# A change to a kernel

A Trainium2 kernel in raw Bass. Each change is traced through the code before it is run; then its result is given, and at the end why.

## The inputs

From the reference program:

~~~python
kernel_name = 'mk_adaln_d2_jaxref_r8_752cd1'
~~~

The reference program's inputs, by name, type and shape:

~~~text
L0_attn_x: float32 [4, 256, 256]
L0_attn_Wq: float32 [256, 2048]
L0_attn_Wk: float32 [256, 2048]
L0_attn_Wv: float32 [256, 2048]
L0_attn_Wz: float32 [256, 2048]
L0_attn_Wa: float32 [256, 16]
L0_attn_Wb: float32 [256, 16]
L0_attn_conv_q_w: float32 [2048, 4]
L0_attn_conv_k_w: float32 [2048, 4]
L0_attn_conv_v_w: float32 [2048, 4]
L0_attn_norm_w: float32 [2048]
L0_attn_Wout: float32 [2048, 256]
L0_ffn_lut: float32 [16]
L0_ffn_gate_idx: int32 [688, 256]
L0_ffn_up_idx: int32 [688, 256]
L0_ffn_down_idx: int32 [256, 688]
L0_c: float32 [4, 256]
L0_wmod: float32 [256, 1536]
L1_attn_wq_codes: float32 [256, 2048]
L1_attn_wq_scales: float32 [8, 2048]
L1_attn_bq: float32 [2048]
L1_attn_wk_codes: float32 [256, 2048]
L1_attn_wk_scales: float32 [8, 2048]
L1_attn_bk: float32 [2048]
L1_attn_wv_codes: float32 [256, 2048]
L1_attn_wv_scales: float32 [8, 2048]
L1_attn_bv: float32 [2048]
L1_attn_wo_codes: float32 [2048, 256]
L1_attn_wo_scales: float32 [64, 256]
L1_attn_bo: float32 [256]
L1_ffn_norm_w: float32 [256]
L1_ffn_gate_w: float32 [32, 256]
L1_ffn_w13: float32 [32, 256, 256]
L1_ffn_w2: float32 [32, 128, 256]
L1_ffn_shared_gate_w: float32 [256, 128]
L1_ffn_shared_up_w: float32 [256, 128]
L1_ffn_shared_down_w: float32 [128, 256]
L1_c: float32 [4, 256]
L1_wmod: float32 [256, 1536]
~~~

## The kernel

This version passes the check below. Parts that the changes do not touch are left out, as marked.

~~~python
from contextlib import ExitStack
import concourse.bass as bass
from concourse import mybir
ALU = mybir.AluOpType
ACT = mybir.ActivationFunctionType
AX = mybir.AxisListType
F32 = mybir.dt.float32
F32R = mybir.dt.float32r
I32 = mybir.dt.int32
U32 = mybir.dt.uint32
P = 128
B, S, D = 4, 256, 256
T = B * S
KC = D // P
NT = T // P
H, HD, TAPS = 16, 128, 4
PAD = TAPS - 1
BAND = T + B * PAD
INTER, LUT = 688, 16
MT = -(-INTER // P)
# ... lines 21 to 28 stand in the diff
SLOTS = E * CAP
NOWHERE = 1 << 20
RING, WRING = 6, 4
HALF = CAP // 2
QKV = 3 * KC * P
EW = 3 * D
SCALE = float(HD) ** -0.5
# ... lines 36 to 39 left out
M_CW, M_NW, M_WBA, M_BQKV, M_BO, M_RMS, M_GW = 0, 192, 208, 272, 320, 322, 324
# ... lines 41 to 46 left out
def build(nc, a, out, b_rows, code_rows):
    ctx = ExitStack()
    slot_rows = nc.dram_tensor("slot_rows", (SLOTS, ROW), F32, kind="Internal").ap()
    out_rows = nc.dram_tensor("out_rows", (T * TOPK, D), F32, kind="Internal").ap()
    named = {}
    def sg(name):
        name = REUSED.get(name, name)
        if name not in named:
            named[name] = ctx.enter_context(nc.semaphore(name))
        return named[name]
# ... lines 57 to 63 left out
    def at(name, n):
        return sg(name), n + (H if name in REUSED else 0)
    def rows_back(t):
        if t < RING:
            return sg(f"moe_xb{t}"), 16 * (-(-(E - t) // RING) + 1)
        return sg(f"moe_w{t - RING}"), 16 * (E // WRING + 1)
    def sb(name, cols, dt=F32):
        return ctx.enter_context(nc.sbuf_tensor(name, [P, cols], dt))[:, :]
# ... lines 72 to 75 left out
    with ctx:
        psum = ctx.enter_context(nc.psum_tensor("psum", [P, 8 * 512], F32))[:, :]
        def bank(i, n=512):
            return psum[:, i * 512:i * 512 + n]
        x_t, h_t = sb("x_t", KC * T), sb("h_t", KC * T)
# ... lines 81 to 86 stand in the diff
        iota_e, tok_id = cst[:, C_IOTA:C_IOTA + E], cst[:, C_TOK:C_TOK + NT]
        small = sb("small", 680)
        used = [0]
        def few(n):
            v = small[:, used[0]:used[0] + n]
            used[0] += n
            assert used[0] <= 640
            return v
        mod = [few(6 * KC * B), few(6 * KC * B)]
        msgn, mabs = few(6 * KC * B), few(6 * KC * B)
        stat, rstd, neg_half = few(NT), few(NT), few(2 * NT)
        ct = [few(KC * B), few(KC * B)]
        a_tok, a_head = few(H * NT), few(NT)
        ssq_s, rqk0, rqk1 = few(2 * NT), few(2 * NT), few(2 * NT)
# ... lines 101 to 109 stand in the diff
            o, v = base, []
            for n in sizes:
                v.append(of[:, o:o + n])
                o += n
            assert o <= ARENA, o
# ... lines 115 to 134 stand in the diff
        p0, p1 = carve(512, 512, base=10 * T)
        pt_h, pt_l = carve(4 * 512, 4 * 512, base=11 * T, of=arena_r)
        code, scl, w10, w11 = carve(QKV, QKV, QKV, QKV, base=15 * T)
        wqh0, wqh1, wql0, wql1 = carve(QK, QK, QK, QK, base=15 * T + 4 * QKV, of=arena_r)
        (wo_c,) = carve(H * D, base=15 * T + 4 * QKV + 4 * QK)
# ... lines 140 to 143 left out
        (xr, we0, we1, we2, we3) = carve(KC * T, EW, EW, EW, EW, base=5 * T)
        we = [we0, we1, we2, we3]
        moe_tiles = carve(*[2 * ROW] * RING, *[2 * CAP] * 2, *[CAP] * 4, *[2 * D] * RING, T, D, base=10 * T)
# ... lines 147 to 154 stand in the diff
            for n in sizes:
                v.append(G[:, o:o + n])
                o += n
# ... lines 158 to 163 stand in the diff
            return v.rearrange("p (b s) -> p b s", b=B)
        def by_tile(v, n=P):
# ... lines 166 to 170 left out
        def modv(l, w, k, b):
            c = (w * KC + k) * B + b
            return mod[l][:, c:c + 1]
        SA, CA, GA, SB_, CB, GB = range(6)
# ... lines 175 to 185 left out
        def var_pe(pe, tag):
# ... lines 187 to 191 left out
            i.then_inc(norm(tag, "rows")[0], 1)
            pe.wait_ge(*norm(tag, "rows_sb"))
# ... lines 194 to 200 left out
        def square_act(act, tag, src, ready):
            for k in range(KC):
                act.wait_ge(*norm(*ready, k))
                nc.scalar.activation(chunk(ln_sq, k), chunk(src, k), ACT.Square).then_inc(norm(tag, "sq")[0], 1)
# ... lines 205 to 209 left out
        def stat_dve(dve, tag, eps):
            dve.wait_ge(*norm(tag, "rows"))
            nc.vector.tensor_copy(ln_b[0:2 * NT, 0:P], bank(2)[0:2 * NT, 0:P]).then_inc(norm(tag, "rows_sb")[0], 1)
            dve.wait_ge(*norm(tag, "var"))
            nc.vector.tensor_scalar(stat, bank(3)[:, 0:NT], 1.0 / D, eps, ALU.mult, ALU.add).then_inc(norm(tag, "stat")[0], 1)
# ... lines 215 to 242 left out
        def residual_dve(dve, done, l, w, y, k):
            for b in range(B):
# ... lines 245 to 255 stand in the diff
            return psum[:, 4 * 512 + i * P:4 * 512 + i * P + P]
        def s_seam(b):
            return psum[:, 4 * 512 + T + b * PAD:4 * 512 + T + b * PAD + PAD]
        def turns0(eng, turn):
# ... lines 260 to 273 left out
        def since(h, n):
            return not isinstance(h, int) or h >= n
# ... lines 276 to 278 left out
        def _(sp):
            sp.dma_start(ct[0], a["c0"]).then_inc(sg("in_c"), 16)
            sp.dma_start(ct[1], a["c1"]).then_inc(sg("in_c"), 16)
            sp.dma_start(x_t, a["x"]).then_inc(sg("in_x"), 16)
            sp.dma_start(cst, a["cst"]).then_inc(sg("in_cst"), 16)
            sp.dma_start(wmod[0], a["wmod0"]).then_inc(sg("in_wmod0"), 16)
# ... lines 285 to 300 stand in the diff
                sp.dma_start(gate[:, 0:T], b_rows[bass.ds(h, 1), :].broadcast_to([P, T])).then_inc(sg("a0_b"), 16)
                for s in "qk":
                    if since(h, 1):
# ... lines 304 to 306 left out
                    sp.dma_start(sw[s][64:128, :], c_[s][0:64, :]).then_inc(sg("a0_sw_" + s), 16)
# ... lines 308 to 318 stand in the diff
                             nil.unsqueeze(1).broadcast_to([P, T * TOPK // (H * P), D])).then_inc(sg("moe_fill"), 16)
# ... lines 320 to 324 left out
                turn(2 * i + 1, i, 1, True)
# ... lines 326 to 337 stand in the diff
                for g in range(4):
# ... lines 339 to 349 left out
            for e in range(WRING):
                sp.dma_start(we[e], a["w_moe"][e]).then_inc(sg(f"moe_w{e}"), 16)
            sp.wait_ge(sg("attn_out"), 2 * KC)
            sp.dma_start(wsh, a["w_moe"][E]).then_inc(sg("moe_wsh"), 16)
            def load_rows(e):
                sp.dma_start(xb[e % RING].rearrange("p (r c) -> p r c", c=ROW),
                             slot_rows[e * CAP:(e + 1) * CAP, :].rearrange("(r p) c -> p r c", p=P))\
                    .then_inc(sg(f"moe_xb{e % RING}"), 16)
# ... lines 358 to 374 stand in the diff
                sp.wait_ge(*at(f"moe_sc{r}", 32 * (-(-(E - r) // RING))))
            sp.dma_start(over[0:E, :], code_rows[0:E, 0:D]).then_inc(sg("in_over"), 16)
            for t in range(NT):
# ... lines 378 to 387 stand in the diff
                pe.wait_ge(sg("silu_c"), 2)
                pe.wait_ge(sg(f"in_wmod{l}"), 16)
                for f in range(6 * KC):
                    for k in range(KC):
                        i = nc.tensor.matmul(bank(6 + l)[:, f * B:f * B + B],
# ... lines 393 to 425 left out
            def turn(h, hh, par, st):
                def w(j, k):
                    return wh[par][:, (j * KC + k) * P:(j * KC + k) * P + P]
                if 1 in st:
                    pe.wait_ge(sg(f"a0_w{par}"), 16 * (hh + 1))
# ... lines 431 to 434 left out
                    project(slot(0), lambda k: w(0, k), P).then_inc(sg("a0_q"), 1)
# ... lines 436 to 441 left out
                if 3 in st:
# ... lines 443 to 446 left out
                    t.then_inc(sg("a0_gT"), 1)
                if 1 in st:
# ... lines 449 to 453 left out
                    project(slot(1), lambda k: w(1, k), P).then_inc(sg("a0_k"), 1)
                    pe.wait_ge(sg("a0_silu_q"), h + 1)
                    project(slot(0), lambda k: w(2, k), P).then_inc(sg("a0_v"), 1)
                if 2 in st:
                    pe.wait_ge(sg("a0_rope_q"), h)
                    pe.wait_ge(sg("a0_rope_k"), h)
                    if since(h, 2):
                        pe.wait_ge(sg("a0_gT_sb"), h - 1)
# ... lines 462 to 491 left out
                if 2 in st:
# ... lines 493 to 495 left out
                    for i in range(NT):
                        o = slot(1)[:, i * P:i * P + P]
                        m = nc.tensor.matmul(o, A[:, i * P:i * P + P], v_tok[:, i * P:i * P + P], start=True, stop=(i % 2 == 0),
                                             skip_group_check=True)
# ... lines 500 to 506 left out
            pe.wait_ge(sg("a0_gT_sb"), H)
# ... lines 508 to 516 left out
                        between()
# ... lines 518 to 527 stand in the diff
                for o in range(KC):
                    for n in range(2):
                        i = nc.tensor.matmul(bank(4 + 2 * o + n), lut_w[0:r, 2 * UPC + m * D + o * P:2 * UPC + m * D + o * P + P],
                                             hsb[m % 2][0:r, n * 512:n * 512 + 512], start=(m == 0), stop=(m == MT - 1))
                    i.then_inc(sg("f_down"), 1)
            for m in range(MT):
# ... lines 534 to 536 left out
                project(slot(0), lambda k: lut_w[:, k * INTER + m * P:k * INTER + m * P + r], r).then_inc(sg("f_g"), 1)
# ... lines 538 to 553 left out
            def turn1(h, hh, par, st):
# ... lines 555 to 581 left out
                if 1 in st:
# ... lines 583 to 585 left out
                    project_by_halves(slot(0), par, 0).then_inc(sg("a1_q"), 1)
# ... lines 587 to 591 left out
                if 1 in st:
# ... lines 593 to 596 left out
                    project_by_halves(slot(1), par, 1).then_inc(sg("a1_k"), 1)
# ... lines 598 to 663 left out
            def turn_rows(e):
                pe.wait_ge(*at(f"moe_xb{e % RING}", 16 * (e // RING + 1)))
# ... lines 666 to 671 left out
                i.then_inc(sg("moe_T"), 1)
            def up_e(e):
                pe.wait_ge(*at(f"moe_w{e % WRING}", 16 * (e // WRING + 1)))
# ... lines 675 to 683 left out
            def down_e(e):
                pe.wait_ge(*at("moe_act", e + 1))
                if e >= 2:
                    pe.wait_ge(*at(f"moe_eo_{e % 2}", e // 2))
# ... lines 688 to 690 left out
                i.then_inc(sg("moe_down"), 1)
# ... lines 692 to 696 left out
            for e in range(E):
                if e + 2 < E:
                    turn_rows(e + 2)
                if e + 1 < E:
# ... lines 701 to 717 stand in the diff
            for l in range(2):
                nc.scalar.activation(ct[l], ct[l], ACT.Silu).then_inc(sg("silu_c"), 1)
            square_act(act, "n0", ln_c, ("n0", "centred"))
            act.wait_ge(sg("ba_ps"), 1)
            nc.scalar.activation(ba_sb, psum[0:2 * H, 4 * 512:4 * 512 + T], ACT.Copy).then_inc(sg("ba_sb"), 1)
            def turn(h, hh, par, st):
# ... lines 724 to 746 left out
                if 3 in st:
                    act.wait_ge(sg("a0_gT"), h - 1)
                    nc.scalar.activation(G[:, bass.ds((h - 2) * T, T)], psum[:, 4 * 512:4 * 512 + T], ACT.Copy,
                                         scale=par_in[:, bass.ds(M_NW + h - 2, 1)]).then_inc(sg("a0_gT_sb"), 1)
                if 1 in st:
# ... lines 752 to 759 left out
                    if since(h, 2):
                        act.wait_ge(sg("a0_gT"), h - 1)
                    nc.scalar.activation(sz[par], slot(1), ACT.Silu).then_inc(sg("a0_silu_z"), 1)
                    act.wait_ge(sg("a0_ab"), h + 1)
                    nc.scalar.activation(gate, gate, ACT.Tanh, scale=0.5).then_inc(sg("a0_tanh"), 1)
                if 2 in st:
# ... lines 766 to 769 left out
                    for i in range(NT):
                        c = slice(i * P, i * P + P)
                        m = nc.scalar.activation(v_tok[:, c], slot(0)[:, c], ACT.Copy,
                                                 scale=rqk[1 - par][:, NT + i:NT + i + 1])
# ... lines 774 to 777 left out
                    for i in range(NT):
# ... lines 779 to 781 left out
                        m = nc.scalar.activation(junk[:, i * P:i * P + P], slot(1)[:, i * P:i * P + P], ACT.Square, scale=rqk[1 - par][:, i:i + 1],
# ... lines 783 to 788 stand in the diff
            for m in range(MT):
# ... lines 790 to 793 left out
                nc.scalar.activation(gsb[0:r, :], slot(0)[0:r, :], ACT.Silu).then_inc(sg("f_silu"), 1)
            square_act(act, "n2", ln_c, ("n2", "centred"))
            def turn1(h, hh, par, st):
                old = 1 - par
                def expo(b):
# ... lines 799 to 804 left out
                    for i in range(2):
                        e = nc.scalar.activation(prob[b % 2][:, i * S:i * S + S], bank(4 + b % 2)[:, i * S:i * S + S], ACT.Exp,
                                                 bias=nmax[:, 2 * b + i:2 * b + i + 1], scale=SCALE,
# ... lines 808 to 834 left out
                if 1 in st:
                    act.wait_ge(sg("a1_v"), h + 1)
                    nc.scalar.activation(v_h[par], slot(0), ACT.Copy).then_inc(sg("a1_hi"), 1)
            for k in range(KC):
                act.wait_ge(*norm("n2", "out", k))
                nc.scalar.activation(chunk(hh_h, k), chunk(h_t, k), ACT.Copy).then_inc(sg("in_hi"), 1)
# ... lines 841 to 844 left out
            nc.scalar.activation(ex, lg, ACT.Exp).then_inc(sg("moe_exp"), 1)
# ... lines 846 to 850 left out
            nc.scalar.activation(sgs, slot(0), ACT.Silu).then_inc(sg("moe_sh_silu"), 1)
            act.wait_ge(*at("moe_wov_ps", 1))
            nc.scalar.activation(wov_t[0:E, :], psum[0:E, 6 * 512:6 * 512 + T], ACT.Copy).then_inc(sg("moe_wov_sb"), 1)
            def rows_e(e):
                act.wait_ge(*at("moe_T", e + 1))
# ... lines 856 to 865 left out
            for e in range(E):
# ... lines 867 to 870 left out
                if e % 2:
                    act.wait_ge(*at("moe_down", e + 1))
                    if e >= RING:
                        act.wait_ge(*at(f"moe_over{e % 2}", 16 * ((e - RING) // 2 + 1)))
                        act.wait_ge(*at(f"moe_sc{e % RING}", 32 * (e // RING)))
                    nc.scalar.activation(eo[e % RING], bank(7), ACT.Copy).then_inc(sg("moe_eo_1"), 1)
        @block.vector
        def _(dve):
            def modulation(l):
                dve.wait_ge(sg("mod_ps"), l + 1)
                n = KC * B
                done = sg("mod")
                nc.vector.tensor_copy(mod[l], bank(6 + l)[:, 0:6 * n]).then_inc(done, 1)
                dve.wait_ge(done, 4 * l + 1)
# ... lines 885 to 890 left out
                i.then_inc(done, 1)
                dve.wait_ge(done, 4 * l + 2)
# ... lines 893 to 895 left out
                i.then_inc(done, 1)
                dve.wait_ge(done, 4 * l + 3)
# ... lines 898 to 900 left out
                i.then_inc(done, 1)
                dve.wait_ge(done, 4 * l + 4)
            dve.wait_ge(sg("in_x"), 16)
            dve.wait_ge(sg("in_cst"), 16)
            centre_dve(dve, "n0")
# ... lines 906 to 916 stand in the diff
            nc.vector.tensor_copy(a_tok.rearrange("p (h i) -> p h i", i=NT),
# ... lines 918 to 920 left out
            def turn(h, hh, par, st):
                def conv(w, s, dst):
                    dve.wait_ge(sg("a0_tap_" + s), h + 1)
                    for j in range(1, TAPS):
                        if j > 1:
                            dve.wait_ge(sg("a0_conv_" + s), 3 * h + j - 1)
                        nc.vector.scalar_tensor_tensor(by_batch(dst), by_batch(u[s])[:, :, j:j + S],
                                                       par_in[:, bass.ds(M_CW + (w * H + h) * TAPS + j, 1)],
                                                       by_batch(dst), ALU.mult, ALU.add).then_inc(sg("a0_conv_" + s), 1)
# ... lines 930 to 944 stand in the diff
                    dve.wait_ge(sg("a0_tanh"), h)
                    nc.vector.scalar_tensor_tensor(by_tile(gm[:, 0:T]), by_tile(gate[:, 0:T]), 1.0, over_tiles(mask, NT),
                                                   ALU.add, ALU.mult)
                    nc.vector.scalar_tensor_tensor(seams(gm), seams(gate), 1.0, over_tiles(seam, B), ALU.add, ALU.mult)\
# ... lines 949 to 951 left out
                if 2 in st:
                    dve.wait_ge(sg("a0_ssqT"), h)
                    if since(h, 2):
# ... lines 955 to 961 stand in the diff
                    dve.wait_ge(sg("a0_gm"), h)
                    if since(h, 2):
                        dve.wait_ge(sg("a0_o"), h - 1)
                    nc.vector.tensor_tensor(A, psum[:, 4 * 512:4 * 512 + BAND], gm, ALU.mult).then_inc(sg("a0_A"), 1)
# ... lines 966 to 972 stand in the diff
                    nc.vector.tensor_copy(rows_sb[0:2 * NT, :], bank(7)[0:2 * NT, 0:P]).then_inc(sg("a0_rows_sb"), 1)
# ... lines 974 to 989 left out
            nc.vector.tensor_reduce(stat, ss_all.rearrange("p (h i) -> p i h", i=NT), AX.X, ALU.add).then_inc(sg("rms_sum"), 1)
# ... lines 991 to 1005 stand in the diff
                    dve.wait_ge(sg("rms_sb"), 1)
                nc.vector.tensor_tensor(chunk(ln_c, k), slot(k), rb, ALU.mult).then_inc(sg("y"), 1)
                dve.wait_ge(sg("y"), k + 1)
                residual_dve(dve, "x_new", 0, GA, ln_c, k)
            dve.wait_ge(sg("x_new"), KC)
            layer_norm_dve(dve, "n1", 0, SB_, CB)
            for m in range(MT):
# ... lines 1013 to 1017 left out
                nc.vector.tensor_tensor(hsb[m % 2][0:r, :], slot(1)[0:r, :], gsb[0:r, :], ALU.mult).then_inc(sg("f_h"), 1)
# ... lines 1019 to 1027 left out
            def turn1(h, hh, par, st):
                old = 1 - par
                def peak(b):
# ... lines 1031 to 1033 left out
                    nc.vector.tensor_reduce(m, by_tile(bank(4 + b % 2), S), AX.X, ALU.max).then_inc(sg("a1_max"), 1)
# ... lines 1035 to 1079 left out
                if 2 in st:
                    dve.wait_ge(sg("a1_o"), h)
                    nc.vector.tensor_scalar(G[:, bass.ds((h - 1) * T, T)], slot(1), par_in[:, bass.ds(M_BQKV + 2 * H + h - 1, 1)],
                                            None, ALU.add).then_inc(sg("a1_o_sb"), 1)
# ... lines 1084 to 1100 left out
            def done(ins):
# ... lines 1102 to 1104 left out
            v3 = {"lg": by_tile(lg, E), "ex": by_tile(ex, E), "mk": by_tile(mk, E), "rank": by_tile(rank, E),
                  "val": by_tile(val, E)}
# ... lines 1107 to 1115 left out
            nc.vector.tensor_tensor(v3["lg"], by_tile(bank(4, NT * E), E), over_cols(mx, E), ALU.subtract)\
                .then_inc(sg("moe_shifted"), 1)
            dve.wait_ge(*at("moe_exp", 1))
            done(nc.vector.tensor_reduce(sm, v3["ex"], AX.X, ALU.add))
            done(nc.vector.reciprocal(sm, sm))
            done(nc.vector.tensor_tensor(v3["ex"], v3["ex"], over_cols(sm, E), ALU.mult))
# ... lines 1122 to 1131 left out
            nc.vector.tensor_reduce(v3["mk"], eq4.rearrange("p j t e -> p t e j"), AX.X, ALU.add).then_inc(sg("moe_mask"), 1)
# ... lines 1133 to 1135 left out
            done(nc.vector.tensor_reduce(v3["rank"], prod4.rearrange("p j t e -> p t e j"), AX.X, ALU.add))
            nc.vector.tensor_tensor(by_tile(xt.bitcast(I32), ROW)[:, :, D:ROW], v3["rank"], over_cols(tok4, E), ALU.add)\
# ... lines 1138 to 1143 left out
            done(nc.vector.tensor_tensor(v3["ex"], v3["ex"], over_cols(sm, E), ALU.mult))
            dve.wait_ge(*at("moe_count", 1))
            count = bank(5, NT * E)
            done(nc.vector.tensor_tensor(v3["val"], by_tile(count, E), far[:, 0:E].unsqueeze(1).broadcast_to([P, NT, E]), ALU.add))
# ... lines 1148 to 1151 left out
            nc.vector.tensor_copy(slot_i.bitcast(I32), slot_f).then_inc(sg("moe_slot"), 1)
            nc.vector.scalar_tensor_tensor(far, count, float(CAP), ex, ALU.is_ge, ALU.mult).then_inc(sg("moe_wov"), 1)
            dve.wait_ge(*at("moe_sh_up", 2))
            dve.wait_ge(*at("moe_sh_silu", 1))
            nc.vector.tensor_tensor(aas, slot(1), sgs, ALU.mult).then_inc(sg("moe_sh_act"), 1)
# ... lines 1157 to 1162 stand in the diff
                    dve.wait_ge(*at("moe_up_1", e - 1))
                nc.vector.tensor_copy(xT[1], bank(1)).then_inc(sg("moe_xT_1"), 1)
            def act_e(e):
                dve.wait_ge(*at("moe_up_1", e + 1))
                dve.wait_ge(*at("moe_silu", e + 1))
                if e >= 2:
# ... lines 1169 to 1177 stand in the diff
                    act_e(e + 1)
                if e % 2 == 0:
                    dve.wait_ge(*at("moe_down", e + 1))
                    if e >= RING:
# ... lines 1182 to 1201 stand in the diff
            nc.gpsimd.memset(nil, 0.0)
# ... lines 1203 to 1214 stand in the diff
            i = nc.gpsimd.memset(rows_sb, 0.0)
            i.then_inc(sg("pool_set"), 1)
            pool.wait_ge(sg("a_sb"), 1)
            pool.wait_ge(sg("in_cst"), 16)
            def turn(h, hh, par, st):
                def blocks(t):
# ... lines 1221 to 1239 stand in the diff
                    nc.gpsimd.tensor_tensor(seams(gate), by_batch(gate[:, 0:T])[:, :, P:P + PAD],
                                            over_cols(a_head.rearrange("p (b j) -> p b j", j=2)[:, :, 0], PAD),
                                            ALU.mult).then_inc(sg("a0_ab_seam"), 1)
                    pool.wait_ge(sg("a0_ab_seam"), h + 1)
                    nc.gpsimd.tensor_tensor(blocks(gate), blocks(gate), over_cols(a_head, P), ALU.mult).then_inc(sg("a0_ab"), 1)
# ... lines 1245 to 1250 left out
                if 1 in st:
                    for j, s in enumerate("qk"):
                        pool.wait_ge(sg("a0_conv_" + s), 3 * h + 3)
                        if since(h, 1):
                            pool.wait_ge(sg("a0_S"), h)
                        nc.gpsimd.tensor_tensor(by_batch(rot[s]), by_batch(c_[s]), over_tiles(cos_t, B), ALU.mult)\
                            .then_inc(sg("a0_rc_" + s), 1)
# ... lines 1258 to 1269 stand in the diff
                if since(h, 2):
# ... lines 1271 to 1292 left out
            for t in range(NT):
                pool.wait_ge(*at("moe_xt", t // 2 + 1))
                for j in range(TOPK):
                    nc.gpsimd.indirect_dma_start(
# ... lines 1297 to 1307 stand in the diff
    import numpy as np
    import concourse.bacc as _bacc
    from concourse.bass_utils import run_bass_kernel_spmd as _run
    x = {k: np.asarray(v) for k, v in inputs.items()}
    def rows(w):
# ... lines 1313 to 1329 left out
    idx = np.zeros((P, LUTC), np.int32)
# ... lines 1331 to 1367 left out
    code_rows = nc.dram_tensor("code_rows", (NE, T), F32, kind="Internal").ap()
# ... lines 1369 to 1372 left out
~~~

## The check

Each version is built for the chip and then run in the instruction-level simulator with its race detector on. The run must end, and the outputs must be finite and agree with the reference within bounds. A version can fail by a data race, a semaphore race, a deadlock, NaN or inf, wrong values, a read of memory that it has not written, or a refusal by the build. The simulator fills memory that was never written with NaN and refuses most reads of bytes that still belong to an earlier tile.

## Change 1, to the kernel above

~~~diff
--- before.py
+++ after.py
@@ -21,8 +21,10 @@
 UPC = KC * INTER
 LUTC = 2 * UPC + MT * D
 LW = LUTC // H
-LTURN = LUT // 2
 LPRE, LPOST = 2 * LW, 6 * LW
+LC = 336
+LCH = -(-LUTC // LC)
+PAIRS = LUT // 2
 E, TOPK, CAP = 32, 4, 256
 NE = E + 1
 ROW = D + E
@@ -81,6 +83,7 @@
         cst, par_in = sb("cst", C_ALL), sb("par_in", M_ALL)
         lut_w, lut_w_r = twice("lut_w", LUTC)
         nowhere, nil = sb("nowhere", ROW), sb("nil", D)
+        lut_idx = lut_w.bitcast(I32)
         ident, ones, inv_d = cst[:, C_ID:C_ID + P], cst[:, C_ONE:C_ONE + P], cst[:, C_INV:C_INV + P]
         strict, mask, seam = cst[:, C_STRICT:C_STRICT + P], cst[:, C_MASK:C_MASK + P], cst[:, C_SEAM:C_SEAM + PAD]
         cos_t, sin_t = cst[:, C_COS:C_COS + S], cst[:, C_SIN:C_SIN + S]
@@ -101,9 +104,9 @@
         rqk = [rqk0, rqk1]
         ss_all = few(H * NT)
         nmax, rsum, rinv = few(8), few(8), few(8)
-        lut = few(LUT)
+        lut, lut_step = few(LUT), few(PAIRS)
         tok4 = few(NT)
-        ARENA = 25408
+        ARENA = 24832
         arena, arena_r = twice("arena", ARENA)
         G, halves = twice("G", H * T)
         def carve(*sizes, base=0, of=arena):
@@ -115,20 +118,18 @@
             return v
         UW = B * (S + PAD)
         (uq, uk, uv, cq, ck, cv0, cv1, swq, swk, qr, kr, sqq, sqk, sz0, sz1, gate, gm, A, v_tok, junk,
-         wh0, wh1, lidx, lt_all, lacc, rows_sb) = carve(
+         rows_sb, wh0, wh1) = carve(
             UW, UW, UW, T, T, T, T, T, T, T, T, T, T, T, T, BAND, BAND, BAND, T, T,
-            4 * KC * P, 4 * KC * P, LW, LTURN * LW, LW, P)
+            P, 4 * KC * P, 4 * KC * P)
         u, c_ = {"q": uq, "k": uk, "v": uv}, {"q": cq, "k": ck}
         sw, rot, sqr = {"q": swq, "k": swk}, {"q": qr, "k": kr}, {"q": sqq, "k": sqk}
         cv, sz, wh = [cv0, cv1], [sz0, sz1], [wh0, wh1]
-        lt = [lt_all[:, j * LW:j * LW + LW] for j in range(LTURN)]
-        lidx_i = lidx.bitcast(I32)
         wmod = [G[:, 0:KC * 6 * D], G[:, KC * 6 * D:2 * KC * 6 * D]]
         ba_sb = G[0:2 * H, 2 * KC * 6 * D:2 * KC * 6 * D + T]
-        (pre_idx, pre_tmp) = carve(LPRE, LUT * LPRE, base=5 * T)
-        ln_c, ln_sq, ln_b, rb, gsb, hsb0, hsb1, post_idx, post_tmp = carve(KC * T, KC * T, T, T, T, T, T, LPOST, 4 * LPOST)
-        post = [post_tmp[:, j * LPOST:j * LPOST + LPOST] for j in range(4)]
-        (wout,) = carve(H * D, base=ARENA - P - (LTURN + 2) * LW - 8 * KC * P)
+        ln_c, ln_sq, ln_b, rb, gsb, hsb0, hsb1, lv0, lv1, lb0, lb1 = carve(
+            KC * T, KC * T, T, T, T, T, T, (PAIRS - 1) * LC, (PAIRS - 1) * LC, LC, LC)
+        lut_v, lut_b0 = [lv0, lv1], [lb0.bitcast(I32), lb1.bitcast(I32)]
+        (wout,) = carve(H * D, base=ARENA - 56 - H * D)
         hsb = [hsb0, hsb1]
         QK = 2 * KC * P
         (qh0, qh1, ql0, ql1, k_h, k_l, vh0, vh1, vl0, vl1) = carve(*[T] * 10, of=arena_r)
@@ -147,8 +148,8 @@
         xb, moe_tiles = moe_tiles[:RING], moe_tiles[RING:]
         xT, sgl, aa, eo = moe_tiles[0:2], moe_tiles[2:4], moe_tiles[4:6], moe_tiles[6:6 + RING]
         wov_t, over = moe_tiles[6 + RING:]
-        (eqall, prod, lg, ex, mk, rank, val, far, m8, mi, mif, slot_f, slot_i, w4, mx, sm) = carve(
-            TOPK * NT * E, TOPK * NT * E, *[NT * E] * 6, NT * 8, NT * 8, NT * 8, NT * TOPK, NT * TOPK, NT * TOPK, NT, NT,
+        (eqall, prod, lg, ex, mk, rank, val, far, m8, mi, mif, slot_f, slot_i, w4, place, mx, sm) = carve(
+            TOPK * NT * E, TOPK * NT * E, *[NT * E] * 6, NT * 8, NT * 8, NT * 8, NT * TOPK, NT * TOPK, NT * TOPK, 2 * E, NT, NT,
             base=10 * T + RING * 2 * ROW + 4 * CAP + 4 * CAP + RING * 2 * D + T + D)
         def carve_g(o, *sizes):
             v = []
@@ -158,6 +159,7 @@
             assert o <= H * T
             return v
         wsh, sgs, aas, y0, xt, o4 = carve_g(0, EW, T, T, KC * T, NT * ROW, NT * TOPK * D)
+        (diag2,) = carve_g(EW, 2 * T)
         def chunk(t, k):
             return t[:, k * T:(k + 1) * T]
         def by_batch(v):
@@ -245,11 +247,10 @@
                 c = slice(k * T + b * S, k * T + b * S + S)
                 i = nc.vector.scalar_tensor_tensor(x_t[:, c], y[:, c], modv(l, w, k, b), x_t[:, c], ALU.mult, ALU.add)
             i.then_inc(sg(done), 1)
-        def post_sum(eng, ops, j, done, c):
-            tail = lut_w[:, LUTC - LPOST:LUTC][:, c]
-            if j > 1:
-                eng.wait_ge(sg(done), j - 1)
-            ops.tensor_tensor(tail, post[0][:, c] if j == 1 else tail, post[j % 4][:, c], ALU.add).then_inc(sg(done), 1)
+        def lut_cols(c):
+            return c * LC, min(LC, LUTC - c * LC)
+        def lut_bit(k, n):
+            return psum[:, 6 * 512 + (k - 1) * LC:6 * 512 + (k - 1) * LC + n].bitcast(I32)
         def slot(i):
             return psum[:, i * T:i * T + T]
         def s_block(i):
@@ -285,16 +286,15 @@
             sp.dma_start(wmod[1], a["wmod1"]).then_inc(sg("in_wmod1"), 16)
             sp.dma_start(par_in, a["par_in"]).then_inc(sg("in_par"), 16)
             sp.dma_start(lut, a["lut"].broadcast_to([P, LUT])).then_inc(sg("in_lut"), 16)
-            sp.dma_start(pre_idx.bitcast(I32), a["idx_pre"]).then_inc(sg("in_idx"), 16)
-            sp.dma_start(lidx_i, a["idx"][0]).then_inc(sg("a0_idx"), 16)
             for par in range(2):
                 sp.dma_start(wh[par], a["w_qkvz"][par]).then_inc(sg(f"a0_w{par}"), 16)
+            sp.dma_start(lut_idx[:, 0:LPRE], a["idx_pre"]).then_inc(sg("in_idx"), 16)
+            sp.dma_start(lut_idx[:, LPRE:LUTC - LPOST].rearrange("p (h c) -> p h c", c=LW),
+                         a["idx"].rearrange("h p c -> p h c")).then_inc(sg("in_idx"), 16)
+            sp.dma_start(lut_idx[:, LUTC - LPOST:LUTC], a["idx_post"]).then_inc(sg("in_idx"), 16)
             sp.wait_ge(sg("ba_sb"), 1)
             sp.dma_start(b_rows, ba_sb[0:H, :]).then_inc(sg("b_rows"), 16)
             sp.wait_ge(sg("b_rows"), 16)
-            def lut_out(h, hh):
-                sp.wait_ge(sg("a0_lut_add"), LTURN * (h + 1))
-                sp.dma_start(lut_w[:, bass.ds(LPRE + hh * LW, LW)], lacc).then_inc(sg("a0_lut_out"), 16)
             def turn(h, hh, par, ahead):
                 if since(h, 1):
                     sp.wait_ge(sg("a0_gm"), h)
@@ -308,11 +308,6 @@
                 if ahead:
                     sp.wait_ge(sg("a0_z"), h + 1)
                     sp.dma_start(wh[par], a["w_qkvz"][h + 2]).then_inc(sg(f"a0_w{par}"), 16)
-                if par == 1:
-                    lut_out(h, hh)
-                    if ahead:
-                        sp.wait_ge(sg("a0_lut_tmp"), LTURN * (h + 1))
-                        sp.dma_start(lidx_i, a["idx"][hh + 1]).then_inc(sg("a0_idx"), 16)
                 sp.dma_start(slot_rows.rearrange("(h p r) c -> h p r c", h=H, p=P)[h],
                              nowhere.unsqueeze(1).broadcast_to([P, SLOTS // (H * P), ROW])).then_inc(sg("moe_fill"), 16)
                 sp.dma_start(out_rows.rearrange("(h p r) c -> h p r c", h=H, p=P)[h],
@@ -326,12 +321,8 @@
             turn(H - 2, H // 2 - 1, 0, False)
             turn(H - 1, H // 2 - 1, 1, False)
             sp.wait_ge(sg("a0_z"), H)
-            sp.wait_ge(sg("a0_lut_out"), 16 * (H // 2))
             sp.dma_start(wout, a["w_out"]).then_inc(sg("in_wout"), 16)
-            sp.wait_ge(sg("a0_gT_sb"), H)
-            sp.dma_start(post_idx.bitcast(I32), a["idx_post"]).then_inc(sg("in_idx"), 16)
-            sp.wait_ge(sg("lut_post_dve"), LUT - 1)
-            sp.wait_ge(sg("lut_post_pool"), LUT - 1)
+            sp.wait_ge(sg("lut_done"), LCH)
             sp.wait_ge(sg("attn_out"), KC)
             def load1(h):
                 sp.dma_start(code, a["qkv_codes"][h]).then_inc(sg("a1_code"), 16)
@@ -358,17 +349,19 @@
             sp.wait_ge(*at("moe_in", 16 * NT * TOPK))
             for e in range(RING):
                 load_rows(e)
-            for e in range(E):
-                sp.wait_ge(*at(f"moe_eo_{e % 2}", e // 2 + 1))
-                if e >= 2:
-                    sp.wait_ge(*at(f"moe_over{e % 2}", 16 * (e // 2)))
-                sp.dma_start(code_rows[e:e + 1, 0:D], eo[e % RING][P - 1:P, D:2 * D]).then_inc(sg(f"moe_over{e % 2}"), 16)
-                if e + WRING < E:
-                    sp.wait_ge(*at("moe_down", e + 1))
-                    sp.dma_start(we[e % WRING], a["w_moe"][e + WRING]).then_inc(sg(f"moe_w{e % WRING}"), 16)
-                if e >= 2 and e - 2 + RING < E:
-                    sp.wait_ge(*at(f"moe_sc{(e - 2) % RING}", 32 * ((e - 2) // RING + 1)))
-                    load_rows(e - 2 + RING)
+            for e in range(-2, E):
+                if 0 <= e + 2 < E - RING:
+                    sp.wait_ge(*at("moe_T", e + 3))
+                    sp.wait_ge(*at("moe_place", e + 3))
+                    load_rows(e + 2 + RING)
+                if e >= 0:
+                    if e + WRING < E:
+                        sp.wait_ge(*at("moe_down", e + 1))
+                        sp.dma_start(we[e % WRING], a["w_moe"][e + WRING]).then_inc(sg(f"moe_w{e % WRING}"), 16)
+                    if e >= 2:
+                        sp.wait_ge(*at(f"moe_over{e % 2}", 16 * (e // 2)))
+                    sp.wait_ge(*at(f"moe_eo_{e % 2}", e // 2 + 1))
+                    sp.dma_start(code_rows[e:e + 1, 0:D], eo[e % RING][P - 1:P, D:2 * D]).then_inc(sg(f"moe_over{e % 2}"), 16)
             for r in range(2):
                 sp.wait_ge(*at(f"moe_over{r}", 16 * (E // 2)))
             for r in range(RING):
@@ -378,10 +371,11 @@
                 sp.dma_start(o4[:, t * TOPK * D:(t + 1) * TOPK * D],
                              out_rows[t * P * TOPK:(t + 1) * P * TOPK, :].rearrange("(p j) c -> p (j c)", j=TOPK))\
                     .then_inc(rows_back(t)[0], 16)
-            for k in range(KC):
-                sp.wait_ge(sg("y_out"), k + 1)
-                sp.dma_start(out[:, k * T:(k + 1) * T], chunk(x_t, k)).then_inc(sg("out_written"), 16)
-            sp.wait_ge(sg("out_written"), 16 * KC)
+            for b in range(B):
+                sp.wait_ge(sg("y_out"), KC * (b + 1))
+                sp.dma_start(out.rearrange("p (k s) -> p k s", k=KC)[:, :, b * S:b * S + S],
+                             x_t.rearrange("p (k s) -> p k s", k=KC)[:, :, b * S:b * S + S]).then_inc(sg("out_written"), 16)
+            sp.wait_ge(sg("out_written"), 16 * B)
         @block.tensor
         def _(pe):
             def modulation(l):
@@ -518,10 +512,7 @@
             out_project(wout, lambda: spread_pe(pe, "r0"))
             layer_norm_pe(pe, "n1", 0)
             pe.wait_ge(*norm("n1", "out"))
-            pe.wait_ge(sg("lut_pre"), LUT - 1)
-            pe.wait_ge(sg("a0_lut_out"), 16 * (H // 2))
-            pe.wait_ge(sg("lut_post_dve"), LUT - 1)
-            pe.wait_ge(sg("lut_post_pool"), LUT - 1)
+            pe.wait_ge(sg("lut_done"), LCH)
             def down(m):
                 r = min(P, INTER - m * P)
                 pe.wait_ge(sg("f_h"), m + 1)
@@ -701,17 +692,23 @@
                     up_e(e + 1)
                 down_e(e)
             pe.wait_ge(sg("in_over"), 16)
-            for m in range(KC):
-                for n in range(2):
-                    nc.tensor.matmul(bank(2 * m + n), over[0:E, m * P:m * P + P], wov_t[0:E, n * 512:n * 512 + 512],
+            pe.wait_ge(*at("moe_diag", 1))
+            for b in range(B):
+                for m in range(KC):
+                    nc.tensor.matmul(bank(KC * b + m, S), over[0:E, m * P:m * P + P], wov_t[0:E, b * S:b * S + S],
                                      start=True, stop=False, skip_group_check=True)
             for t in range(NT):
-                pe.wait_ge(*at("moe_sum", TOPK * (t + 1)))
-                for m in range(KC):
-                    i = nc.tensor.matmul(psum[:, m * T + t * P:m * T + t * P + P],
-                                         o4[:, t * TOPK * D + m * P:t * TOPK * D + m * P + P], ident,
-                                         start=False, stop=(t % 4 == 3), skip_group_check=True)
-            i.then_inc(sg("moe_routed"), 1)
+                pe.wait_ge(*rows_back(t))
+                for j in (2, 3, 0):
+                    if j == 0:
+                        pe.wait_ge(*at("moe_sum", 2 * (t + 1)))
+                    for m in range(KC):
+                        o = (t * TOPK + j) * D + m * P
+                        i = nc.tensor.matmul(bank(KC * (t // 2) + m)[:, (t % 2) * P:(t % 2) * P + P], o4[:, o:o + P],
+                                             diag2[:, (2 * t + j - 2) * P:(2 * t + j - 1) * P] if j else ident,
+                                             start=False, stop=(j == 0), skip_group_check=True)
+                if t % 2:
+                    i.then_inc(sg("moe_routed"), 1)
         @block.scalar
         def _(act):
             act.wait_ge(sg("in_c"), 32)
@@ -783,6 +780,18 @@
                                                  accum_out=ss_all[:, bass.ds((h - 1) * NT + i, 1)])
                     m.then_inc(sg("a0_sqo"), 1)
             turns0(act, turn)
+            for c in range(LCH):
+                o, n = lut_cols(c)
+                act.wait_ge(sg("lut_b0"), c + 1)
+                if c >= 2:
+                    act.wait_ge(sg("lut_done"), c - 1)
+                for p in range(1, PAIRS):
+                    i = nc.scalar.activation(lut_v[c % 2][:, (p - 1) * LC:(p - 1) * LC + n], lut_b0[c % 2][:, 0:n], ACT.Identity,
+                                             bias=lut[:, 2 * p:2 * p + 1], scale=lut_step[:, p:p + 1])
+                i.then_inc(sg("lut_v"), 1)
+                act.wait_ge(sg("lut_bits"), c + 1)
+                nc.scalar.activation(lut_w[:, o:o + n], lut_b0[c % 2][:, 0:n], ACT.Identity, bias=lut[:, 0:1],
+                                     scale=lut_step[:, 0:1]).then_inc(sg("lut_v0"), 1)
             act.wait_ge(*norm("r0", "spread"))
             nc.scalar.activation(rb, psum[:, 4 * 512:4 * 512 + T], ACT.Copy).then_inc(sg("rms_sb"), 1)
             square_act(act, "n1", ln_c, ("n1", "centred"))
@@ -906,11 +915,6 @@
             modulation(0)
             stat_dve(dve, "n0", 1e-5)
             diag_dve(dve, "n0")
-            dve.wait_ge(sg("in_lut"), 16)
-            dve.wait_ge(sg("in_idx"), 16)
-            for j in range(LUT):
-                nc.vector.tensor_scalar(pre_tmp[:, j * LPRE:j * LPRE + LPRE], pre_idx.bitcast(I32), float(j), lut[:, j:j + 1],
-                                        ALU.is_equal, ALU.mult).then_inc(sg("lut_tmp"), 1)
             modulate_dve(dve, "n0", 0, SA, CA)
             modulation(1)
             dve.wait_ge(sg("ba_ps"), 2)
@@ -930,15 +934,6 @@
                 def rope(s):
                     dve.wait_ge(sg("a0_rs_" + s), h + 1)
                     nc.vector.tensor_tensor(rot[s], rot[s], sw[s], ALU.add).then_inc(sg("a0_rope_" + s), 1)
-                def look(js):
-                    for j in js:
-                        if j == 0 and par == 0:
-                            dve.wait_ge(sg("a0_idx"), 16 * (hh + 1))
-                        if j == 0 and since(h, 1):
-                            dve.wait_ge(sg("a0_lut_add"), LTURN * h)
-                        n = par * LTURN + j
-                        nc.vector.tensor_scalar(lt[j], lidx_i, float(n), lut[:, n:n + 1], ALU.is_equal, ALU.mult)\
-                            .then_inc(sg("a0_lut_tmp"), 1)
                 def seams(t):
                     return t[:, T:BAND].rearrange("p (b j) -> p b j", j=PAD)
                 if 2 in st:
@@ -955,7 +950,6 @@
                         dve.wait_ge(sg("a0_rqk"), h - 1)
                     nc.vector.tensor_scalar(ssq_s, bank(7)[:, P:P + 2 * NT], 1e-24, None, ALU.max).then_inc(sg("a0_ssq_s"), 1)
                 if 1 in st:
-                    look(range(0, LTURN // 2))
                     conv(1, "k", ck)
                 if 2 in st:
                     dve.wait_ge(sg("a0_S"), h)
@@ -966,7 +960,6 @@
                 if 1 in st:
                     conv(2, "v", cv[par])
                     rope("q")
-                    look(range(LTURN // 2, LTURN))
                     dve.wait_ge(sg("a0_ssq"), h + 1)
                     if since(h, 1):
                         dve.wait_ge(sg("a0_ssqT"), h)
@@ -991,15 +984,40 @@
             dve.wait_ge(sg("rms_sum"), 1)
             nc.vector.tensor_scalar(stat, stat, 1.0 / (H * HD), 1e-6, ALU.mult, ALU.add).then_inc(norm("r0", "stat")[0], 1)
             diag_dve(dve, "r0")
-            dve.wait_ge(sg("in_idx"), 32)
-            for j in range(LUT):
-                if j >= len(post):
-                    dve.wait_ge(sg("lut_post_pool"), max(1, j - len(post)))
-                nc.vector.tensor_scalar(post[j % 4], post_idx.bitcast(I32), float(j), lut[:, j:j + 1],
-                                        ALU.is_equal, ALU.mult).then_inc(sg("lut_tmp"), 1)
-                if j:
-                    dve.wait_ge(sg("lut_tmp"), LUT + j + 1)
-                    post_sum(dve, nc.vector, j, "lut_post_dve", slice(0, LPOST // 2))
+            dve.wait_ge(sg("in_lut"), 16)
+            dve.wait_ge(sg("in_idx"), 48)
+            lut2 = lut.rearrange("p (j i) -> p j i", i=2)
+            nc.vector.tensor_tensor(lut_step, lut2[:, :, 1], lut2[:, :, 0], ALU.subtract)
+            def low_bit(c):
+                o, n = lut_cols(c)
+                if c >= 2:
+                    dve.wait_ge(sg("lut_v0"), c - 1)
+                nc.vector.tensor_scalar(lut_b0[c % 2][:, 0:n], lut_idx[:, o:o + n], 1, None, ALU.bitwise_and)\
+                    .then_inc(sg("lut_b0"), 1)
+            dve.wait_ge(sg("a0_gT"), H)
+            low_bit(0)
+            for c in range(LCH):
+                o, n = lut_cols(c)
+                if c + 1 < LCH:
+                    low_bit(c + 1)
+                if c:
+                    dve.wait_ge(sg("lut_done"), c)
+                for k in range(1, 4):
+                    i = nc.vector.tensor_scalar(lut_bit(k, n), lut_idx[:, o:o + n], 1 << k, None, ALU.bitwise_and)
+                i.then_inc(sg("lut_bits"), 1)
+                dve.wait_ge(sg("lut_bits"), c + 1)
+                dve.wait_ge(sg("lut_v"), c + 1)
+                def v(p):
+                    return lut_v[c % 2][:, (p - 1) * LC:(p - 1) * LC + n] if p else lut_w[:, o:o + n]
+                for k in range(1, 4):
+                    for p in range(PAIRS - (1 << k), -1, -(1 << k)):
+                        if k == 1 and p == 0:
+                            dve.wait_ge(sg("lut_v0"), c + 1)
+                        i = nc.vector.copy_predicated(v(p), lut_bit(k, n), v(p + (1 << (k - 1))))
+                    if k < 3:
+                        i.then_inc(sg("lut_sel"), 1)
+                        dve.wait_ge(sg("lut_sel"), 2 * c + k)
+                i.then_inc(sg("lut_done"), 1)
             for k in range(KC):
                 dve.wait_ge(sg("attn_out"), k + 1)
                 if k == 0:
@@ -1157,6 +1175,10 @@
             for k in range(KC):
                 dve.wait_ge(*at("moe_sh_down", k + 1))
                 nc.vector.tensor_tensor(chunk(y0, k), slot(k), chunk(h_t, k), ALU.add).then_inc(sg("moe_y0"), 1)
+            def place_e(e):
+                dve.wait_ge(*at(f"moe_xb{e % RING}", 16 * (e // RING + 1)))
+                nc.vector.tensor_copy(place.bitcast(I32)[:, 2 * e:2 * e + 2],
+                                      xb[e % RING].bitcast(I32).rearrange("p (r c) -> p r c", c=ROW)[:, :, D + e]).then_inc(sg("moe_place"), 1)
             def rows_e(e):
                 dve.wait_ge(*at("moe_T", e + 1))
                 if e >= 2:
@@ -1169,9 +1191,13 @@
                     dve.wait_ge(*at("moe_down", e - 1))
                 nc.vector.tensor_tensor(aa[e % 2], bank(3 + 2 * (e % 2))[:, 0:CAP], sgl[e % 2], ALU.mult)\
                     .then_inc(sg("moe_act"), 1)
+            place_e(0)
             rows_e(1)
+            place_e(1)
             act_e(0)
             for e in range(E):
+                if e + 2 < E:
+                    place_e(e + 2)
                 if e % 2 and e + 2 < E:
                     rows_e(e + 2)
                 if e + 1 < E:
@@ -1182,20 +1208,32 @@
                         dve.wait_ge(*at(f"moe_over{e % 2}", 16 * ((e - RING) // 2 + 1)))
                         dve.wait_ge(*at(f"moe_sc{e % RING}", 32 * (e // RING)))
                     nc.vector.tensor_copy(eo[e % RING], bank(6)).then_inc(sg("moe_eo_0"), 1)
+            def last_e(b):
+                dve.wait_ge(*at("moe_routed", b + 1))
+                for k in range(KC):
+                    c = slice(k * T + b * S, k * T + b * S + S)
+                    nc.vector.tensor_tensor(ln_c[:, c], bank(KC * b + k, S), y0[:, c], ALU.add).then_inc(sg("y"), 1)
+                for k in range(KC):
+                    c = slice(k * T + b * S, k * T + b * S + S)
+                    dve.wait_ge(sg("y"), 2 * KC + b * KC + k + 1)
+                    nc.vector.scalar_tensor_tensor(x_t[:, c], ln_c[:, c], modv(1, GB, k, b), x_t[:, c], ALU.mult, ALU.add)\
+                        .then_inc(sg("y_out"), 1)
+            for t in range(NT):
+                for j in range(2):
+                    i = nc.vector.tensor_scalar(diag2[:, (2 * t + j) * P:(2 * t + j + 1) * P], ident,
+                                                w4[:, t * TOPK + 2 + j:t * TOPK + 3 + j], None, ALU.mult)
+            i.then_inc(sg("moe_diag"), 1)
             for t in range(NT):
                 rows = o4[:, t * TOPK * D:(t + 1) * TOPK * D]
                 dve.wait_ge(*rows_back(t))
                 nc.vector.tensor_scalar(rows[:, 0:D], rows[:, 0:D], w4[:, t * TOPK:t * TOPK + 1], None, ALU.mult)\
                     .then_inc(sg("moe_sum"), 1)
-                for j in range(1, TOPK):
-                    dve.wait_ge(*at("moe_sum", TOPK * t + j))
-                    nc.vector.scalar_tensor_tensor(rows[:, 0:D], rows[:, j * D:(j + 1) * D], w4[:, t * TOPK + j:t * TOPK + j + 1],
-                                                   rows[:, 0:D], ALU.mult, ALU.add).then_inc(sg("moe_sum"), 1)
-            dve.wait_ge(*at("moe_routed", 1))
-            for k in range(KC):
-                nc.vector.tensor_tensor(chunk(ln_c, k), slot(k), chunk(y0, k), ALU.add).then_inc(sg("y"), 1)
-                dve.wait_ge(sg("y"), 2 * KC + k + 1)
-                residual_dve(dve, "y_out", 1, GB, ln_c, k)
+                dve.wait_ge(*at("moe_sum", 2 * t + 1))
+                nc.vector.scalar_tensor_tensor(rows[:, 0:D], rows[:, D:2 * D], w4[:, t * TOPK + 1:t * TOPK + 2],
+                                               rows[:, 0:D], ALU.mult, ALU.add).then_inc(sg("moe_sum"), 1)
+                if t % 2 and t > 1:
+                    last_e(t // 2 - 1)
+            last_e(B - 1)
         @block.gpsimd
         def _(pool):
             nc.gpsimd.memset(neg_half, -0.5).then_inc(sg("pool_set"), 1)
@@ -1203,12 +1241,6 @@
             nc.gpsimd.memset(nowhere.bitcast(I32), NOWHERE).then_inc(sg("pool_fill"), 1)
             pool.wait_ge(sg("pool_set"), 1)
             rstd_pool(pool, "n0")
-            for j in range(1, LUT):
-                pool.wait_ge(sg("lut_tmp"), j + 1)
-                if j > 1:
-                    pool.wait_ge(sg("lut_pre"), j - 1)
-                nc.gpsimd.tensor_tensor(lut_w[:, 0:LPRE], pre_tmp[:, 0:LPRE] if j == 1 else lut_w[:, 0:LPRE],
-                                        pre_tmp[:, j * LPRE:j * LPRE + LPRE], ALU.add).then_inc(sg("lut_pre"), 1)
             pool.wait_ge(*norm("n0", "out"))
             for s in "qkv":
                 nc.gpsimd.memset(by_batch(u[s])[:, :, 0:PAD], 0.0)
@@ -1221,19 +1253,9 @@
                     return by_tile(t[:, 0:T])
                 def seams(t):
                     return t[:, T:BAND].rearrange("p (b j) -> p b j", j=PAD)
-                def add(js):
-                    for j in js:
-                        if j == 0 and par == 0:
-                            continue
-                        pool.wait_ge(sg("a0_lut_tmp"), LTURN * h + j + 1)
-                        if j == 1 and par == 0:
-                            if since(h, 1):
-                                pool.wait_ge(sg("a0_lut_out"), 16 * hh)
-                            nc.gpsimd.tensor_tensor(lacc, lt[0], lt[1], ALU.add).then_inc(sg("a0_lut_add"), 2)
-                        else:
-                            pool.wait_ge(sg("a0_lut_add"), LTURN * h + j)
-                            nc.gpsimd.tensor_tensor(lacc, lacc, lt[j], ALU.add).then_inc(sg("a0_lut_add"), 1)
-                if 1 in st:
+                if 1 in st:
+                    if since(h, 1):
+                        pool.wait_ge(sg("a0_ab"), h)
                     nc.gpsimd.tensor_copy(a_head, a_tok[:, bass.ds(h * NT, NT)]).then_inc(sg("a0_a"), 1)
                     pool.wait_ge(sg("a0_a"), h + 1)
                     pool.wait_ge(sg("a0_b"), 16 * (h + 1))
@@ -1258,12 +1280,8 @@
                         pool.wait_ge(sg("a0_sw_" + s), 32 * (h + 1))
                         nc.gpsimd.tensor_tensor(by_batch(sw[s]), by_batch(sw[s]), over_tiles(sin_t, B), ALU.mult)\
                             .then_inc(sg("a0_rs_" + s), 1)
-                        add(range(j * LTURN // 2, (j + 1) * LTURN // 2))
             turns0(pool, turn)
             rstd_pool(pool, "r0")
-            for j in range(1, LUT):
-                pool.wait_ge(sg("lut_tmp"), LUT + j + 1)
-                post_sum(pool, nc.gpsimd, j, "lut_post_pool", slice(LPOST // 2, LPOST))
             rstd_pool(pool, "n1")
             def weights(h, par):
                 pool.wait_ge(sg("a1_code"), 80 * (h + 1))
@@ -1297,11 +1315,12 @@
                         slot_rows, bass.IndirectOffsetOnAxis(slot_i.bitcast(I32)[:, j * NT + t:j * NT + t + 1], 0),
                         xt[:, t * ROW:(t + 1) * ROW], None, bounds_check=SLOTS - 1, oob_is_err=False).then_inc(sg("moe_in"), 16)
             for e in range(E):
+                pool.wait_ge(*at("moe_place", e + 1))
                 pool.wait_ge(*at(f"moe_eo_{e % 2}", e // 2 + 1))
                 for r in range(2):
-                    c = r * ROW + D + e
+                    c = 2 * e + r
                     nc.gpsimd.indirect_dma_start(
-                        out_rows, bass.IndirectOffsetOnAxis(xb[e % RING].bitcast(I32)[:, c:c + 1], 0),
+                        out_rows, bass.IndirectOffsetOnAxis(place.bitcast(I32)[:, c:c + 1], 0),
                         eo[e % RING][:, r * D:(r + 1) * D], None, bounds_check=T * TOPK - 1, oob_is_err=False)\
                         .then_inc(sg(f"moe_sc{e % RING}"), 16)
 def kernel(**inputs):
~~~

### Trace

1. The diff by hunk.
 - Constants: LTURN goes; LC=336, LCH, PAIRS=8 come.
 - `lut_idx` is an int32 view of `lut_w`; `lut_step` joins `small`; ARENA becomes 24832.
 - Carves: `rows_sb` and `wh` move, `lv0/lv1/lb0/lb1` replace the post buffers, `wout` rebased, `place` and `diag2` added.
 - `lut_cols`, `lut_bit` (PSUM banks 6 and 7) replace `post_sum`.
 - SP: index DMAs into `lut_w`; lookup DMAs removed; expert loop reordered; output stored by batch.
 - PE: waits `lut_done`; routed sum per batch with `diag2`.
 - ACT: new loop (`lut_v`, `lut_v0`). DVE: lookup by selects; `place_e`, `last_e`, `moe_diag`. Pool: adds removed, `a0_ab` wait added, scatter reads `place`.

2. Space. In `small`: 96+96+32+16+128+8+48+128+24 = 576, then `lut` 16, `lut_step` 8, `tok4` 8 gives 608, under 640. First arena carve: 3*1036+12*1024+3*1036+2*1024 = 20552, `rows_sb` to 20680, `wh` to 22728. `wout` starts at 24832-56-4096 = 20680, just past `rows_sb`, and ends at 24776. The LN carve: 9216, two of 2352 to 13920, two of 336 to 14592. MoE tiles end at 20096; the next carve adds 3952, ending at 24048. The layer 1 carve ends at 15360+3072+2048+4096 = 24576. All asserts hold, and the arena shrinks.

3. Index coverage. LUTC = 2752+1536 = 4288, LW=268, LPRE=536, LPOST=1608. The middle is 2144 = 8*268, matching the eight `a["idx"][hh]` the old loop loaded. Three DMAs of 16 on `in_idx`, and DVE waits `sg("in_idx"), 48`, the full total. LCH = 13; chunk 12 starts at 4032 with n=256. Every column is loaded before it is read.

4. Lookup arithmetic. `v(p)` starts as lut[2p] + b0*(lut[2p+1]-lut[2p]). k=1: p = 6,4,2,0 takes p+1. k=2: p = 4,0 takes p+2. k=3: p = 0 takes p+4. That selects lut[b0+2b1+4b2+8b3]. The masks hold 2, 4 or 8, nonzero when set. The difference form costs one rounding. Values are right.

5. Does anything overwrite index bits too early? `v(0)` is `lut_w[:, o:o+n]`, the indices themselves. ACT writes it after `act.wait_ge(sg("lut_bits"), c + 1)`, incremented on the last of three mask instructions; `low_bit(c)` ran earlier in that same FIFO. Closed by that wait.

6. Lookup rings. Trip c=0: DVE does `low_bit(0)`, `low_bit(1)`, masks, `lut_bits`=1, and waits `lut_v`>=1. ACT waits `lut_b0`>=1, writes seven slots, then slot 0. c=2: ACT reuses `lut_v[0]` after `lut_done`>=1, so chunk 0 is finished. `low_bit(2)`, issued in trip 1, waits `lut_v0`>=1, ACT's last read of `lut_b0[0]`. Masks wait `lut_done`>=c. c=12: no further `low_bit`; `lut_done` reaches 13. No wait needs a later step of its own producer: `lut_v0` for c needs only `lut_bits` c+1, already issued before DVE waits on it. No cycle.

7. Same-engine reads after writes. The Trainium skill's VectorE page says the drain does not make a same-engine read safe. Masks to selects: `dve.wait_ge(sg("lut_bits"), c + 1)`. Between select levels: `lut_sel` at 2c+1 and 2c+2. Within a level the destinations and sources are disjoint pairs. `lut_step` is read by ACT alone; it has no increment, but the next DVE instruction carrying one is `low_bit(0)` on the strict FIFO, after an intervening wait on `a0_gT`, and ACT waits `lut_b0`>=1. ACT's `lut` read follows DVE's `in_lut` wait by the same chain.

8. Are the lookup buffers still live? Columns 9216 to 14592 cover the end of `swk`, then `qr`, `kr`, `sqq`, `sqk`, `sz0` and the first 220 of `sz1`. DVE waits `a0_gT`>=H first. ACT itself reuses `sz[par]` after `a0_gT` h-1, so that count stands for the last use of a head's `sz`; the other buffers feed work upstream of the same transpose. The consuming lines of `sz` are left out, so this rests on that printed guard.

9. PSUM. Masks sit at 6*512 to 6*512+1008, banks 6 and 7, int32, four bytes, legal for a VectorE write; the middle mask crosses a bank line. The seam scores (bank 6) and the sums (bank 7) precede `a0_gT`=H. Afterwards, until its `lut_done` wait, PE uses slots 0 and 1 (banks 0 to 3) and the spread in banks 4 and 5. Each select has one PSUM input, the mask. No collision shows.

10. Removed work in the layer 0 turns. Pool loses its waits on DVE. `a_head` is rewritten after the new `pool.wait_ge(sg("a0_ab"), h)`. `gate` is safe through `a0_gm` on SP then `a0_b`. `rot` keeps `a0_S`. SP drops `a0_lut_out` before `wout`, whose target now holds only `wh`; `a0_z`=H guards it. Semaphores: eight names leave, eight come.

11. Expert rings. SP at e=-2 waits `moe_T`>=1 and `moe_place`>=1, then loads rows 6 into `xb[0]`. At e=23 it loads 31. PE's transposes and `place_e` are the readers that remain in print, since Pool now reads `place[2e+r]`. `place_e(6)` runs in DVE trip 4 and needs a load SP issued at e=-2. In general DVE trip k needs SP trip k-6, which waits at most on transpose and place k-3; the trip before it waits on eo k-7. No cycle. Each `moe_xb` load follows both consumers of the former one. `eo` reuse still waits `moe_over` and `moe_sc`. Pool's next scatter on one semaphore follows `moe_eo`, which followed 32*(e//RING). The int copies stay below 2^24, NOWHERE = 2^20 included.

12. Final sum. `diag2` is G columns 768 to 2816, exactly `sgs` and `aas`; DVE already waited `moe_sh_down` for KC and is `sgs`'s reader. Tile index ends at 15, column 2048. PE waits `moe_diag`, and `in_over`, which follows all eo reads of banks 6 and 7. Each bank 2b+m gets one `start=True`, covering 256 columns; t lands in bank 2(t//2)+m, half t%2, with `start=False`, so bits are set and it adds. j=2,3 use w4 columns 2 and 3; j=0 waits `moe_sum`>=2(t+1) for terms 0 and 1. DVE writes only rows 0:D while PE reads 2D:4D.

13. Tail order. `moe_routed` is t//2+1. `last_e(0)` is at t=3, when sums 1 to 4 needed by t=0,1 are issued; last is `last_e(3)`. PE writes other banks while DVE reads 2b and 2b+1. `y` waits 4+2b+k+1, matching two increments per batch on the old base of four. SP waits `y_out` 2(b+1) and stores that batch; `out_written` ends at 64.

14. Operand legality. `bitwise_and` keeps int32 on both sides with an integer immediate. ACT takes an int32 input with per-partition bias and scale, within what the ScalarE page allows for pointers. The Trainium skill does not say which dtype a predicate must have; int32 is the integer form here. This is a residual risk only.

15. Weighing. No step leaves a fault. The riskiest new access is ACT's in-place write over the indices in `lut_w`, closed by `act.wait_ge(sg("lut_bits"), c + 1)`; next is the scratch over `sz`, closed by `dve.wait_ge(sg("a0_gT"), H)`. The forecast is that the version passes.

Verdict before the run: it passes the check (chance of passing: 83 in 100).

### Result

The version passed the check. It also gave the right result on a Trainium2 chip.

## Why change 1 passed

A near version failed with a data race:

~~~text
PsumBankConflict: PSUM bank conflict (core 0): DVE READ(psum) and the earlier PE WRITE(psum) both use PSUM bank 0, partitions 0-31, and nothing orders them: the earlier instruction is PE instruction #3802 and engine DVE is only synchronized with PE instructions through #3793.
Prior Instruction I-2590 :  PE Matmult out=[dt.float32@psum_set+384:[[4096, 128], [1, 128]]] in=[dt.float32@G_set+1664:[[16384, 128], [1, 128]], dt.float32@G_set+11008:[[16384, 128], [1, 128]]] start_tensor_calc=False stop_tensor_calc=False tile_size=(128, 128) tile_position=(0, 0) 
[cut]
~~~

From that version to this one:

~~~diff
--- before.py
+++ after.py
@@ -694,7 +694,7 @@
             pe.wait_ge(sg("in_over"), 16)
             pe.wait_ge(*at("moe_diag", 1))
-            for m in range(KC):
-                for n in range(2):
-                    nc.tensor.matmul(bank(2 * m + n), over[0:E, m * P:m * P + P], wov_t[0:E, n * 512:n * 512 + 512],
+            for b in range(B):
+                for m in range(KC):
+                    nc.tensor.matmul(bank(KC * b + m, S), over[0:E, m * P:m * P + P], wov_t[0:E, b * S:b * S + S],
                                      start=True, stop=False, skip_group_check=True)
             for t in range(NT):
@@ -705,5 +705,5 @@
                     for m in range(KC):
                         o = (t * TOPK + j) * D + m * P
-                        i = nc.tensor.matmul(psum[:, m * T + t * P:m * T + t * P + P], o4[:, o:o + P],
+                        i = nc.tensor.matmul(bank(KC * (t // 2) + m)[:, (t % 2) * P:(t % 2) * P + P], o4[:, o:o + P],
                                              diag2[:, (2 * t + j - 2) * P:(2 * t + j - 1) * P] if j else ident,
                                              start=False, stop=(j == 0), skip_group_check=True)
@@ -1213,5 +1213,5 @@
                 for k in range(KC):
                     c = slice(k * T + b * S, k * T + b * S + S)
-                    nc.vector.tensor_tensor(ln_c[:, c], psum[:, c], y0[:, c], ALU.add).then_inc(sg("y"), 1)
+                    nc.vector.tensor_tensor(ln_c[:, c], bank(KC * b + k, S), y0[:, c], ALU.add).then_inc(sg("y"), 1)
                 for k in range(KC):
                     c = slice(k * T + b * S, k * T + b * S + S)
~~~

The easiest place to break is the tail, where DVE's `last_e(b)` reads PSUM while PE already accumulates the next batch. The line that keeps it right is `bank(KC * (t // 2) + m)`, matched by `bank(KC * b + m, S)` in the opening matmuls and `bank(KC * b + k, S)` in `last_e`. Each batch owns two banks: batch 0 has banks 0 and 1, and t=2 and t=3 write banks 2 and 3.

The near version wrote `psum[:, m * T + t * P:m * T + t * P + P]`. For m=0, t=0 to 3 fill columns 0 to 511, which is all of bank 0, so batches 0 and 1 shared it. The message's matmul writes `psum+384`: m=0, t=3. Its operand `G_set+1664` is `diag2` block 7, so j=3. Counting back from #3802 over two matmuls of t=3 and six of t=2, #3793 is t=1's last matmul, which raises `moe_routed` to 1. The DVE read is likely `last_e(0)` with k=0; the message does not name it. The columns differ (0 to 255 against 384 to 511), yet the bank is the same.

The rule is in the message, and the Trainium skill's PSUM page agrees: two engines collide by bank and quadrant, not by address.

The trace in hindsight. The forecast was right. Step 13 decided it with "PE writes other banks while DVE reads 2b and 2b+1", resting on step 12's "t lands in bank 2(t//2)+m". The near version's run confirms that this is the line that matters, although step 15 ranked the in-place write over the indices as riskiest. No step that decides the verdict is false, but two are inexact. Step 10's "Pool loses its waits on DVE" is too wide: only the lookup waits on `a0_lut_tmp` and `lut_tmp` go, and `pool.wait_ge(sg("a0_conv_" + s), 3 * h + 3)` still waits on DVE. Step 4's "one rounding" is short, because the subtraction into `lut_step` and the activation's multiply-add can each round. Step 8 rested on left-out uses of `sz`, and step 14 left the predicate's dtype open. The simulator pass and the right result on the chip settle both doubts for this kernel.

To carry over. When a final sum is split so that VectorE reads one part while TensorE still accumulates the next, compute the PSUM bank of every part. Disjoint columns in one bank are not enough without a wait.
